# A change to a kernel

A Trainium2 kernel in raw Bass. Each change is traced through the code before it is run; then its result is given, and at the end why.

## The kernel

This version passes the check below. Parts that the changes do not touch are left out, as marked.

~~~python
from contextlib import ExitStack, contextmanager
import concourse.bass as bass
from concourse import mybir
F32 = mybir.dt.float32
BF16 = mybir.dt.bfloat16
F16 = mybir.dt.float16
I32 = mybir.dt.int32
U32 = mybir.dt.uint32
ALU = mybir.AluOpType
ACT = mybir.ActivationFunctionType
AX_X = mybir.AxisListType.X
RMAX = bass.bass_isa.ReduceOp.max
P = 128
EPS = 1e-5
CHUNK = 5
GT = 8
UP = 256.0
PARTS = ((0, 0), (0, 1), (1, 0))
SLOTS = 4
def held(eng, passed, sem, value):
    eng.wait_ge(sem, value)
    if not isinstance(value, int):
        eng.sem_inc(passed, 1)
class Chain:
    def __init__(self, eng, sem, passed):
        self.eng, self.sem, self.passed = eng, sem, passed
        self.base = 0
        self.n = 0
    def __call__(self, ins):
        ins.then_inc(self.sem, 1)
        self.n += 1
        held(self.eng, self.passed, self.sem, self.base + self.n)
    @contextmanager
    def loop(self, trips, per):
        start = self.n
        with self.eng.Fori(0, trips) as i:
            self.base, self.n = i * per + start, 0
            yield i
            assert self.n == per, (self.n, per)
        self.base, self.n = 0, start + trips * per
def gps_layer(nc, x, src, dst, gW, gb, ggamma, gbeta, wqkv, bqkv, ng, nb, wfc1, bfc1, wfc2, bfc2,
              Wr, br, lng, lnb, W1, b1, W2, b2, out):
    N, D = x.shape
    NE = src.shape[0]
    E, _, H = W1.shape
    HID = wfc1.shape[1]
    K = D // P
    KM = HID // P
    KH = H // P
    T = -(-N // P)
    LAST = N - (T - 1) * P
    NC = T // CHUNK
    G = -(-NE // (P * GT))
    EG = P * GT
    EL = NE - (G - 1) * EG
    EROW, EREM = EL // GT, EL % GT
    HI = 32
    PAD_DST = P * HI + P - 1
    TOPK = 2
    HD = 64
    SCALE = float(HD) ** -0.5
    W = TOPK * N // P + E
    WC = K * H + KH * D
    EARLY = 1
    assert T == NC * CHUNK and D == K * P and 2 * T + 2 == G and G % SLOTS == 0 and G // 2 == T + 1
    table = nc.dram_tensor("h_table", (T * P, D), F32).ap()
    slots = nc.dram_tensor("slot_rows", ((W + 1) * P, D), F32).ap()
    yrows = nc.dram_tensor("expert_rows", (W * P, D), F32).ap()
    with ExitStack() as ctx:
        ctx.enter_context(nc.allow_non_contiguous_dma("index lists of eight edges a partition"))
        def sb(name, shape, dt=F32):
            return ctx.enter_context(nc.sbuf_tensor(name, shape, dt))
        def sem(name):
            return ctx.enter_context(nc.semaphore(name))
# ... lines 75 to 78 left out
        def room(cols):
            a = cursor[0]
            cursor[0] += cols
            assert cursor[0] <= E * WC
            return wall[:, a:a + cols]
# ... lines 84 to 112 left out
        NV = 2 * K + KM + K + 2 * E * K + E * KH
# ... lines 114 to 124 left out
        iota_f = sb("iota_f", [P, P])
        iota_b = sb("iota_b", [P, P], BF16)
        iotap = sb("iotap", [P, 1])
        before = sb("before", [P, P])
        ones = sb("ones", [P, P])
        zeros = room(512)
# ... lines 131 to 172 left out
        r1 = sb("r1", [P, T])
        r2 = sb("r2", [P, T])
# ... lines 175 to 183 left out
        tl = sb("tl", [P, 4, E])
        tl_i = sb("tl_i", [P, E], I32)
        pos_i = sb("pos_i", [P, TOPK, T], I32)
        tile_f = sb("tile_f", [P, W + 1])
        tile_e = sb("tile_e", [P, W + 1], I32)
        acc_flat = acc[:, :, :].rearrange("p t d -> p (t d)")
        c2 = [0]
        def late(cols):
            a = c2[0]
            c2[0] += cols
            assert c2[0] <= (T + 1) * D
            return acc_flat[:, a:a + cols]
        xe = late(D)
        xeT_f = late(D)
        xeT = [late(D // 2).bitcast(F16) for _ in range(2)]
        b2t = late(2 * D).rearrange("p (s d) -> p s d", s=2)
        h_f = late(H)
        h_pair = [late(H // 2).bitcast(F16) for _ in range(2)]
        bcol = late(KH)
        ys = late(D)
        gcol = late(2 * K)
        y1 = wall[:, 0:T * D].rearrange("p (t d) -> p t d", t=T)
        y2 = wall[:, T * D:2 * T * D].rearrange("p (t d) -> p t d", t=T)
        bank = [ctx.enter_context(nc.psum_tensor(f"bank{i}", [P, 512], F32)) for i in range(8)]
        w1e = wall[:, :].rearrange("p (e c) -> p e c", e=E)
        wpair = wall[:, :].bitcast(F16).rearrange("p (n h) -> p n h", h=2)
        NFC = (K * HID + KM * D) // 1024
        CC = 1024
        split_hi = [x2T[:, 4 * b:4 * b + 4, :].rearrange("p u d -> p (u d)").bitcast(F16) for b in range(2)]
        passed = sem("passed")
# ... lines 214 to 223 left out
        slots_zeroed = sem("slots_zeroed")
# ... lines 225 to 288 left out
        rows_routed = sem("rows_routed")
        xe_in = sem("xe_in")
        bias_in = sem("bias_in")
# ... lines 292 to 298 left out
        xe_transposed = sem("xe_transposed")
        xeT_ready = sem("xeT_ready")
        up_done = sem("up_done")
        activated = sem("activated")
        hidden_hi = sem("hidden_hi")
        hidden_lo = sem("hidden_lo")
        down_done = sem("down_done")
        y_ready = sem("y_ready")
# ... lines 307 to 312 left out
        def _(sp):
            sp.wait_ge(cleared, 3)
            sp.dma_start(xn[:, 0:T - 1, :], x[0:(T - 1) * P, :].rearrange("(t p) d -> p t d", p=P)).then_inc(x_in, 16)
            sp.dma_start(xn[0:LAST, T - 1, :], x[(T - 1) * P:N, :]).then_inc(x_in, 16)
            for buf, vec in ((dst_i, dst), (src_i[:, :], src)):
                v = buf[:, 0:G * GT].rearrange("p (g j) -> p g j", j=GT)
                sp.dma_start(v[:, 0:G - 1, :], vec[0:(G - 1) * EG].rearrange("(g p j) -> p g j", p=P, j=GT)).then_inc(edges_in, 16)
                sp.dma_start(v[0:EROW, G - 1, :], vec[(G - 1) * EG:(G - 1) * EG + EROW * GT].rearrange("(p j) -> p j", j=GT)).then_inc(edges_in, 16)
                sp.dma_start(v[EROW:EROW + 1, G - 1, 0:EREM], vec[NE - EREM:NE].rearrange("(p j) -> p j", p=1)).then_inc(edges_in, 16)
            sp.dma_start(gW_s, gW.rearrange("(k p) n -> p k n", p=P)).then_inc(weights_in, 16)
            sp.dma_start(wqkv_s, wqkv.rearrange("(k p) n -> p k n", p=P)).then_inc(weights_in, 16)
            sp.dma_start(wfc1_s, wfc1.rearrange("(k p) n -> p k n", p=P)).then_inc(weights_in, 16)
            sp.dma_start(wfc2_s, wfc2.rearrange("(k p) n -> p k n", p=P)).then_inc(weights_in, 16)
            sp.dma_start(wr_s[:, :, :], Wr.rearrange("(k p) n -> p k n", p=P)).then_inc(weights_in, 16)
            def load_expert(e, done):
                sp.dma_start(w1e[:, e, 0:K * H].rearrange("p (k n) -> p k n", k=K),
                             W1[e].rearrange("(k p) n -> p k n", p=P)).then_inc(done, 16)
                sp.dma_start(w1e[:, e, K * H:WC].rearrange("p (k n) -> p k n", k=KH),
                             W2[e].rearrange("(k p) n -> p k n", p=P)).then_inc(done, 16)
            for e in range(EARLY):
                load_expert(e, early_in)
            sp.wait_ge(consts, 1)
            sp.dma_start(slots.rearrange("(w p) d -> p w d", p=P),
                         zeros[:, 0:D].unsqueeze(1).to_broadcast([P, W + 1, D])).then_inc(slots_zeroed, 16)
            for c in range(NC):
                sp.wait_ge(table_ready, c + 1)
                sp.dma_start(table[c * CHUNK * P:(c + 1) * CHUNK * P, :].rearrange("(t p) d -> p t d", p=P),
                             acc[:, c * CHUNK:(c + 1) * CHUNK, :]).then_inc(table_stored, 16)
            sp.dma_start(xtile[:, 0, :], x[0:P, :]).then_inc(xtile_in, 16)
            with sp.Fori(0, T - 2) as t:
                held(sp, passed, xtile_in, 16 * t + 16)
                held(sp, passed, mix_added, t + 1)
                sp.dma_start(xtile[:, (t + 1) % 2, :], x[bass.ds((t + 1) * P, P), :]).then_inc(xtile_in, 16)
            sp.wait_ge(xtile_in, 16 * (T - 1))
            sp.wait_ge(mix_added, T - 1)
            sp.dma_start(xtile[0:LAST, (T - 1) % 2, :], x[(T - 1) * P:N, :]).then_inc(xtile_in, 16)
            sp.wait_ge(aggregated, 1)
            sp.wait_ge(mix_added, T + 1)
            sp.wait_ge(idx_ready, G + 1)
            sp.wait_ge(slots_zeroed, 16)
            for e in range(EARLY, E):
                load_expert(e, late_in)
            sp.wait_ge(rows_routed, 16 * TOPK * T)
            sp.sem_inc(xe_transposed, 1)
            with sp.Fori(0, W) as w:
                held(sp, passed, xe_transposed, w + 1)
                sp.dma_start(xe, slots[bass.ts(w, P), :]).then_inc(xe_in, 16)
                e = sp.value_load(tile_e[0:1, bass.ds(w, 1)], min_val=0, max_val=E - 1)
                held(sp, passed, y_ready, w + 1)
                sp.dma_start(b2t[:, w % 2, :], b2[e, :].partition_broadcast(P)).then_inc(bias_in, 16)
            sp.wait_ge(xe_transposed, W + 1)
            sp.dma_start(xe, slots[W * P:(W + 1) * P, :]).then_inc(xe_in, 16)
            for c in range(NC):
                a = c * CHUNK
                n = CHUNK if c < NC - 1 else CHUNK - 1
                sp.wait_ge(out_ready, c + 1)
                sp.dma_start(out[a * P:(a + n) * P, :].rearrange("(t p) d -> p t d", p=P), xn[:, a:a + n, :]).then_inc(out_stored, 16)
            sp.dma_start(out[(T - 1) * P:N, :], xn[0:LAST, T - 1, :]).then_inc(out_stored, 16)
            sp.wait_ge(out_stored, 16 * (NC + 1))
        @block.gpsimd
        def _(pool):
# ... lines 374 to 379 left out
            g.memset(acc[:, T, :], 0.0).then_inc(cleared, 1)
            pool.wait_ge(extremes, 1)
            g.partition_all_reduce(gall[:, :, :].rearrange("p a g -> p (a g)"), gm[:, :, :].rearrange("p a g -> p (a g)"), P, RMAX).then_inc(extremes_all, 1)
            pool.sem_inc(halves_summed, 2 * SLOTS)
            pool.wait_ge(edges_in, 96)
            g.tensor_copy(idx_s[0][:, :], src_i[:, 0:GT]).then_inc(idx_ready, 1)
            pool.wait_ge(table_stored, 16 * NC)
            def gather(g_, slot, turn_before):
                held(pool, passed, halves_summed, 2 * g_ + 2)
                held(pool, passed, idx_ready, g_ + 1)
                for j in range(GT):
                    g.indirect_dma_start(ring[:, slot * GT + j, :], None, table,
                                         bass.IndirectOffsetOnAxis(ap=idx_s[slot][:, j:j + 1].bitcast(U32), axis=0)).then_inc(gathered[slot], 16)
                    if j == GT // 2 - 1:
                        if turn_before is not None:
                            held(pool, passed, gathered[slot - 1], turn_before * (16 * GT))
                            pool.sem_inc(groups_ready, 1)
                        g.tensor_copy(idx_s[(slot + 1) % SLOTS][:, :], src_i[:, bass.ds((g_ + 1) * GT, GT)]).then_inc(idx_ready, 1)
            gather(0, 0, None)
            TURNS = (G - 1) // SLOTS
# ... lines 400 to 402 left out
            for g_ in range(SLOTS * TURNS + 1, G):
                gather(g_, g_ % SLOTS, TURNS + 1)
            pool.wait_ge(gathered[(G - 1) % SLOTS], G // SLOTS * (16 * GT))
            pool.sem_inc(groups_ready, 1)
            pool.wait_ge(windows_known, 1)
            wide = pool.value_load(wide_i[0:1, 0:1], min_val=0, max_val=1)
            with pool.If(wide):
                pool.wait_ge(groups_added, G + 1)
                g.dma_start(acc[:, 0:T, :], table.rearrange("(t p) d -> p t d", p=P)).then_inc(wide_reloaded, 16)
                pool.wait_ge(idx_ready, G + 1)
                pool.sem_inc(wide_summed, 1)
                with pool.Fori(0, G) as q:
                    held(pool, passed, wide_summed, q * T + 1)
                    g.tensor_copy(idx_s[0][:, :], src_i[:, bass.ds(q * GT, GT)]).then_inc(wide_idx, 1)
                    held(pool, passed, wide_idx, q + 1)
                    for j in range(GT):
                        g.indirect_dma_start(ring[:, j, :], None, table,
                                             bass.IndirectOffsetOnAxis(ap=idx_s[0][:, j:j + 1].bitcast(U32), axis=0)).then_inc(wide_gathered, 16)
            pool.wait_ge(x3_ready, NC)
            pool.wait_ge(pos_ready, 1)
            pool.wait_ge(slots_zeroed, 16)
            for t in range(T):
                n = P if t < T - 1 else LAST
                for j in range(TOPK):
                    g.indirect_dma_start(slots, bass.IndirectOffsetOnAxis(ap=pos_i[0:n, j, t:t + 1].bitcast(U32), axis=0),
                                         acc[0:n, t, :], None).then_inc(rows_routed, 16)
            with pool.Fori(0, W) as w:
                held(pool, passed, y_ready, w + (TOPK + 1))
                g.dma_start(yrows[bass.ts(w, P), :], ys).then_inc(y_stored, 16)
            pool.wait_ge(y_stored, 16 * W)
            for t in range(T):
                n = P if t < T - 1 else LAST
                for j, y in enumerate((y1, y2)):
                    g.indirect_dma_start(y[0:n, t, :], None, yrows,
                                         bass.IndirectOffsetOnAxis(ap=pos_i[0:n, j, t:t + 1].bitcast(U32), axis=0)).then_inc(picked[t // CHUNK], 16)
        @block.scalar
        def _(act):
# ... lines 440 to 442 left out
            for r, mat in ((VLG, lng), (VLB, lnb)):
                act.dma_start(vrow[r:r + E * K, :], mat.rearrange("e (k p) -> (e k) p", p=P)).then_inc(vrows_in, 16)
            act.dma_start(vrow[VB1:VB1 + E * KH, :], b1.rearrange("e (k p) -> (e k) p", p=P)).then_inc(vrows_in, 16)
            act.dma_start(bqkv_s[0:1, :], bqkv.unsqueeze(0)).then_inc(rows_in, 16)
            act.dma_start(bfc2_s[0:1, :], bfc2.unsqueeze(0)).then_inc(rows_in, 16)
            act.dma_start(br_s[:, :], br.unsqueeze(0)).then_inc(rows_in, 16)
            for buf, vec in ((gb_b, gb), (gg_b, ggamma), (gbe_b, gbeta)):
                act.dma_start(buf[:, :], vec.partition_broadcast(P)).then_inc(bcast_in, 16)
            act.wait_ge(vcol_ps, 1)
            s.activation(vcol[:, :], bank[7][:, 0:NV], ACT.Copy).then_inc(vcol_ok, 1)
            act.wait_ge(wT_ps, 1)
            s.activation(gWT, bank[6][:, :].rearrange("p (k n) -> p k n", k=K), ACT.Copy).then_inc(wT_ok, 1)
            act.wait_ge(wT_ps, 2)
            s.activation(wqT, bank[7][:, :].rearrange("p (k n) -> p k n", k=K), ACT.Copy).then_inc(wT_ok, 1)
            for c in range(NC):
                act.wait_ge(var_ready, c + 1)
# ... lines 459 to 462 left out
            for c in range(NFC):
                a = slice(c * CC, (c + 1) * CC)
                if c:
                    act.wait_ge(fc_split, c)
                s.activation(wfc_hi[0], wfc[:, a], ACT.Copy, scale=UP).then_inc(fc_hi, 1)
                act.wait_ge(fc_lo, c + 1)
                s.activation(wfc_pair[:, a, 0], wfc_hi[0], ACT.Copy).then_inc(fc_split, 1)
            act.sem_inc(xs_used, 1)
            with act.Fori(0, T) as t:
                held(act, passed, xs_used, t + 1)
                s.activation(xs, xn[:, t, :], ACT.Copy).then_inc(xs_ready, 1)
                held(act, passed, xT_ps, t + 1)
                s.activation(xT_s, bank[2][:, 0:D].rearrange("p (k n) -> p k n", k=K), ACT.Copy).then_inc(xT_ready, 1)
                held(act, passed, h_ps, t + 1)
                s.activation(acc[:, t, :], bank[4][:, 0:D], ACT.Copy).then_inc(h_ready, 1)
# ... lines 478 to 499 left out
            def mixer_activate(t):
                held(act, passed, fc1_ps, t + 1)
                held(act, passed, fc1_lo, t + 1)
                for m in range(KM):
                    ins = s.activation(h1_f[:, m * P:(m + 1) * P], bank[2 + m // 4][:, m % 4 * P:(m % 4 + 1) * P], ACT.Gelu,
                                       bias=vcol[:, VF1 + m:VF1 + m + 1], scale=1.0 / UP)
                ins.then_inc(fc1_act, 1)
                held(act, passed, fc1_act, t + 1)
            mixer_activate(0)
            s.activation(h1[0], h1_f, ACT.Copy).then_inc(fc1_hi, 1)
            with act.Fori(0, T - 1) as i:
                mixer_activate(i + 1)
                held(act, passed, fc2_ps, i + 1)
                s.activation(h1[0], h1_f, ACT.Copy).then_inc(fc1_hi, 1)
            act.wait_ge(var_ready, NC + 3)
            s.activation(std[:, :], var[:, :], ACT.Sqrt).then_inc(std_ready, 1)
            for c in range(NC):
# ... lines 517 to 538 left out
                act.wait_ge(lg_ps, c + 1)
                s.activation(lg[:, a, :], bank[4][:, 0:CHUNK * E].rearrange("p (t e) -> p t e", t=CHUNK), ACT.Copy).then_inc(lg_ready, 1)
            act.wait_ge(rt_dve, 1)
            s.activation(pr[:, :, :], lg[:, :, :], ACT.Exp).then_inc(rt_act, 1)
# ... lines 543 to 545 left out
            with act.Fori(0, E * WC // CC // 2) as i:
                for b in range(2):
                    c = 2 * i + b
                    s.activation(split_hi[b], wall[:, bass.ts(c, CC)], ACT.Copy, scale=UP).then_inc(split_cast, 1)
                for b in range(2):
                    c = 2 * i + b
                    held(act, passed, split_low, c + 2)
                    s.activation(wpair[:, bass.ts(c, CC), 0], split_hi[b], ACT.Copy).then_inc(weights_split, 1)
                held(act, passed, weights_split, 2 * i + 2)
            b1_cols = vcol[:, VB1:VB1 + E * KH].rearrange("p (e k) -> p e k", k=KH)
            act.wait_ge(rows_routed, 16 * TOPK * T)
            act.sem_inc(hidden_lo, 1)
            def activate(w):
                e = act.value_load(tile_e[0:1, bass.ds(w, 1)], min_val=0, max_val=E - 1)
                s.activation(bcol, b1_cols[:, e, :], ACT.Copy).then_inc(act_step, 1)
                held(act, passed, act_step, w + 1)
                held(act, passed, up_done, w + 1)
                held(act, passed, hidden_lo, w + 1)
                for m in range(KH):
                    ins = s.activation(h_f[:, m * P:(m + 1) * P], bank[m // 4][:, m % 4 * P:(m % 4 + 1) * P], ACT.Gelu,
                                       bias=bcol[:, m:m + 1], scale=1.0 / UP)
                ins.then_inc(activated, 1)
                held(act, passed, activated, w + 1)
            activate(0)
            s.activation(h_pair[0], h_f, ACT.Copy).then_inc(hidden_hi, 1)
            with act.Fori(0, W - 1) as i:
                activate(i + 1)
                held(act, passed, down_done, i + 1)
                s.activation(h_pair[0], h_f, ACT.Copy).then_inc(hidden_hi, 1)
        @block.tensor
        def _(pe):
            t_ = nc.tensor
            mm = t_.matmul
            def blocks(bk, n=K):
                return bank[bk][:, 0:n * P].rearrange("p (k n) -> p k n", k=n)
# ... lines 581 to 597 left out
            def histogram(b):
                for h in range(2):
                    held(pe, passed, onehot_made, 2 * b + h + 1)
                    for j in range(GT):
                        ins = mm(bank[1][:, HI:2 * HI], hot_lo[h][:, j, :], hot_hi[h][:, j, :], start=False, stop=False, skip_group_check=True)
                    ins.then_inc(onehot_used, 1)
# ... lines 604 to 657 left out
            def group(g):
                held(pe, passed, groups_ready, g + 1)
                held(pe, passed, groups_added, g + 1)
                half = GT // 2
                for h in range(2):
                    held(pe, passed, hot_ready, 2 * g + h + 1)
                    for j in range(half):
                        ins = mm(bank[0][:, 0:D], hot[h][:, j, :], ring[:, g % SLOTS * GT + (h * half + j), :],
                                 start=(h == 0 and j == 0), stop=(h == 1 and j == half - 1))
                    ins.then_inc(halves_summed, 1)
# ... lines 668 to 684 left out
            def mixer_up(t):
                held(pe, passed, hn_ready, t + 1)
                for k in range(K):
                    ins = t_.transpose(bank[4][:, k * P:(k + 1) * P], hn_s[:, k * P:(k + 1) * P], ident[:, :])
                ins.then_inc(hnT_ps, 1)
            def mixer_hidden(t):
                held(pe, passed, hnT_ready, t + 1)
                if not isinstance(t, int) or t > 0:
                    held(pe, passed, fc1_act, t)
                for m in range(KM):
                    n = 0
                    for k in range(K):
                        for wh, xh in PARTS:
                            n += 1
                            ins = mm(bank[2 + m // 4][:, m % 4 * P:(m % 4 + 1) * P], fc1_pair[:, k, m * P:(m + 1) * P, wh],
                                     hnT[xh][:, k * P:(k + 1) * P], start=(n == 1), stop=(n == K * len(PARTS)))
                ins.then_inc(fc1_ps, 1)
            def mixer_down(t):
                held(pe, passed, fc1_lo, t + 2)
                held(pe, passed, mix_added, t + 1)
                for m in range(KM):
                    for wh, xh in PARTS:
                        mm(bank[5][:, 0:D], h1[xh][:, m * P:(m + 1) * P], fc2_pair[:, m, :, wh], start=(m == 0 and wh == 0 and xh == 0), stop=False)
                mm(bank[5][:, 0:D], ones[0:1, :], bfc2_s[0:1, :], start=False, stop=True).then_inc(fc2_ps, 1)
# ... lines 709 to 752 left out
            taken = tmpr.rearrange("p t e -> p (t e)")
            mm(bank[2][:, 0:T * E], before[:, :], taken, start=True, stop=True).then_inc(rt_pe, 1)
            mm(bank[3][:, 0:T * E], ones[:, :], taken, start=True, stop=True).then_inc(rt_pe, 1)
            def transpose_rows(w):
                held(pe, passed, xe_in, 16 * w + 16)
                for k in range(K):
                    ins = t_.transpose(bank[6][:, k * P:(k + 1) * P], xe[:, k * P:(k + 1) * P], ident[:, :])
                ins.then_inc(xe_transposed, 1)
            pairs = wpair.rearrange("p (e n) h -> p e n h", e=E)
            def up(w):
                e = pe.value_load(tile_e[0:1, bass.ds(w, 1)], min_val=0, max_val=E - 1)
                held(pe, passed, xeT_ready, w + 1)
                if not isinstance(w, int):
                    held(pe, passed, activated, w)
                for m in range(KH):
                    n = 0
                    for k in range(K):
                        for wh, xh in PARTS:
                            n += 1
                            c = k * H + m * P
                            ins = mm(bank[m // 4][:, m % 4 * P:(m % 4 + 1) * P], pairs[:, e, c:c + P, wh],
                                     xeT[xh][:, k * P:(k + 1) * P], start=(n == 1), stop=(n == K * len(PARTS)))
                ins.then_inc(up_done, 1)
            def down(w):
                e = pe.value_load(tile_e[0:1, bass.ds(w, 1)], min_val=0, max_val=E - 1)
                held(pe, passed, hidden_lo, w + 2)
                held(pe, passed, y_ready, w + TOPK)
                n = 0
                for m in range(KH):
                    for wh, xh in PARTS:
                        n += 1
                        c = K * H + m * D
                        ins = mm(bank[7][:, 0:D], h_pair[xh][:, m * P:(m + 1) * P], pairs[:, e, c:c + D, wh],
                                 start=(n == 1), stop=(n == KH * len(PARTS)))
                ins.then_inc(down_done, 1)
            pe.wait_ge(weights_split, E * WC // CC)
            transpose_rows(0)
            up(0)
            transpose_rows(1)
            with pe.Fori(0, W - 1) as i:
                up(i + 1)
                transpose_rows(i + 2)
                down(i)
            down(W - 1)
        @block.vector
        def _(dve):
            v = nc.vector
# ... lines 800 to 807 left out
            v.tensor_scalar(before[:, :], iota_f[:, :], iotap[:, :], None, ALU.is_gt)
            v.tensor_scalar(ident[:, :], iota_f[:, :], iotap[:, :], None, ALU.is_equal).then_inc(consts, 1)
            def statistics(n, inv_n=1.0 / D):
                me, ve, mo, vo = (st[:, 0:n, q] for q in (1, 2, 4, 5))
                v.tensor_tensor(small[:, 0, 0:n], me, mo, ALU.add)
                v.tensor_tensor(small[:, 1, 0:n], me, mo, ALU.subtract)
                step(v.tensor_tensor(small[:, 2, 0:n], ve, vo, ALU.add))
                v.tensor_scalar(mean[:, 0:n], small[:, 0, 0:n], 0.5, None, ALU.mult)
                v.scalar_tensor_tensor(small[:, 3, 0:n], small[:, 1, 0:n], 0.25, small[:, 1, 0:n], ALU.mult, ALU.mult)
                step(v.tensor_scalar(small[:, 2, 0:n], small[:, 2, 0:n], inv_n, EPS, ALU.mult, ALU.add))
                v.tensor_tensor(var[:, 0:n], small[:, 2, 0:n], small[:, 3, 0:n], ALU.add).then_inc(var_ready, 1)
            def normalise(dest, source, n):
                for u in range(n):
                    ins = v.tensor_scalar(dest[:, u, :], source[:, u, :], mean[:, u:u + 1], rstd[:, u:u + 1],
                                          ALU.subtract, ALU.mult)
                return ins
# ... lines 824 to 839 left out
            dve.wait_ge(rows_in, 48)
            v.tensor_scalar(bfc2_s[0:1, :], bfc2_s[0:1, :], UP, None, ALU.mult).then_inc(fc_bias, 1)
            dve.wait_ge(x_in, 32)
            for c in range(NC):
# ... lines 844 to 917 left out
            def window_hot(g, h):
                held(dve, passed, halves_summed, 2 * SLOTS + 2 * g + h - 1)
                v.tensor_tensor(hot[h], lo_f[:, g, h * (GT // 2):(h + 1) * (GT // 2)].unsqueeze(2).to_broadcast([P, GT // 2, P]),
                                iota_f[:, :].unsqueeze(1).to_broadcast([P, GT // 2, P]), ALU.is_equal).then_inc(hot_ready, 1)
            def window_hots(g):
                for h in range(2):
                    window_hot(g, h)
            def add_window(g):
                held(dve, passed, halves_summed, 2 * SLOTS + 2 * g + 2)
                held(dve, passed, groups_added, g + 1)
                b = dve.value_load(blk_i[0:1, bass.ds(g, 1)], min_val=0, max_val=T - 1)
                v.scalar_tensor_tensor(acc[:, b, :], bank[0][:, 0:D], mhi[:, bass.ds(g, 1)], acc[:, b, :], ALU.mult, ALU.add)
                v.scalar_tensor_tensor(acc[:, b + 1, :], bank[0][:, 0:D], mlo[:, bass.ds(g, 1)], acc[:, b + 1, :],
                                       ALU.mult, ALU.add).then_inc(groups_added, 1)
# ... lines 932 to 944 left out
            def normal_tile(t):
                v.tensor_scalar(hn_s, xn[:, t, :], mean[:, bass.ds(t, 1)], rstd[:, bass.ds(t, 1)], ALU.subtract, ALU.mult).then_inc(hn_ready, 1)
            def split_tile(t, last=False):
                held(dve, passed, hnT_ps, t + 1)
                for k in range(K):
                    ins = v.tensor_scalar(hnT_f[:, k * P:(k + 1) * P], bank[4][:, k * P:(k + 1) * P],
                                          vcol[:, VNG + k:VNG + k + 1], vcol[:, VNB + k:VNB + k + 1], ALU.mult, ALU.add)
                step(ins)
                step(v.tensor_copy(hnT[0], hnT_f))
                v.tensor_tensor(hnT[1], hnT_f, hnT[0], ALU.subtract).then_inc(hnT_ready, 1)
            def low_hidden(t):
                held(dve, passed, fc1_hi, t + 1)
                v.tensor_tensor(h1[1], h1_f, h1[0], ALU.subtract).then_inc(fc1_lo, 1)
            def add_mixer(t):
                held(dve, passed, fc2_ps, t + 1)
                step(v.scalar_tensor_tensor(xn[:, t, :], bank[5][:, 0:D], 1.0 / UP, xn[:, t, :], ALU.mult, ALU.add))
                held(dve, passed, xtile_in, 16 * t + 16)
                v.tensor_tensor(xn[:, t, :], xn[:, t, :], xtile[:, t % 2, :], ALU.add).then_inc(mix_added, 1)
# ... lines 963 to 1027 left out
            def graph_branch(c):
                tiles = range(c * CHUNK, (c + 1) * CHUNK)
                for t in tiles:
                    ins = v.scalar_tensor_tensor(acc[:, t, :], acc[:, t, :], mean[:, t:t + 1], gg_b[:, :], ALU.subtract, ALU.mult)
                step(ins)
                for t in tiles:
                    ins = v.scalar_tensor_tensor(acc[:, t, :], acc[:, t, :], rstd[:, t:t + 1], gbe_b[:, :], ALU.mult, ALU.add)
                step(ins)
                a = slice(c * CHUNK, (c + 1) * CHUNK)
                step(v.scalar_tensor_tensor(xn[:, a, :], acc[:, a, :], 0.0, xn[:, a, :], ALU.max, ALU.add))
# ... lines 1038 to 1050 left out
            def second_scales(c):
                a = slice(c * CHUNK, (c + 1) * CHUNK)
                dve.wait_ge(std_ready, NC + 4 + 2 * c)
                step(v.reciprocal(scale2[:, a], std[:, a]))
                v.scalar_tensor_tensor(bias2[:, a], mean2[:, a], -1.0, scale2[:, a], ALU.mult, ALU.mult)
                step(v.tensor_tensor(raw2[:, a], raw2[:, a], scale2[:, a], ALU.mult))
                step(v.tensor_tensor(raw2[:, a], raw2[:, a], scale2[:, a], ALU.mult))
                v.tensor_scalar(var_b[:, a], raw2[:, a], EPS, None, ALU.add).then_inc(var_ready, 1)
            def third_scales(c):
                a = slice(c * CHUNK, (c + 1) * CHUNK)
                dve.wait_ge(std_ready, NC + 5 + 2 * c)
                v.reciprocal(scale3[:, a], std_b[:, a]).then_inc(scale3_ready, 1)
# ... lines 1063 to 1073 left out
            def per_tile(a):
                return a[:, :].unsqueeze(2).to_broadcast([P, T, E])
            io8 = iota_f[:, 0:E].unsqueeze(1).to_broadcast([P, T, E])
            step(v.tensor_reduce(r1[:, :], lg[:, :, :], AX_X, ALU.max))
            v.tensor_tensor(lg[:, :, :], lg[:, :, :], per_tile(r1), ALU.subtract).then_inc(rt_dve, 1)
            dve.wait_ge(rt_act, 1)
            step(v.tensor_reduce(r1[:, :], pr[:, :, :], AX_X, ALU.add))
            step(v.reciprocal(r1[:, :], r1[:, :]))
            step(v.tensor_tensor(pr[:, :, :], pr[:, :, :], per_tile(r1), ALU.mult))
            def largest(mask, top):
                step(v.tensor_reduce(top[:, :], pr[:, :, :], AX_X, ALU.max))
                step(v.tensor_tensor(tmpr, pr[:, :, :], per_tile(top), ALU.is_lt))
                step(v.scalar_tensor_tensor(tmpr, tmpr, float(E), io8, ALU.mult, ALU.add))
                step(v.tensor_reduce(r2[:, :], tmpr, AX_X, ALU.min))
                step(v.tensor_tensor(mask[:, :, :], io8, per_tile(r2), ALU.is_equal))
# ... lines 1089 to 1115 left out
                step(v.tensor_tensor(m[:, :, :], m[:, :, :], pos, ALU.mult))
                step(v.tensor_reduce(r1[:, :], m[:, :, :], AX_X, ALU.add))
                step(v.tensor_copy(pos_i[:, j, :], r1[:, :]))
            step(v.tensor_scalar(tile_f[:, :], iota_f[:, 0:W + 1], tl[:, 3, 1:2], None, ALU.is_ge))
            for e in range(2, E):
                step(v.scalar_tensor_tensor(tile_f[:, :], iota_f[:, 0:W + 1], tl[:, 3, e:e + 1], tile_f[:, :], ALU.is_ge, ALU.add))
            v.tensor_copy(tile_e[:, :], tile_f[:, :]).then_inc(pos_ready, 1)
            dve.wait_ge(pos_ready, 1)
            with dve.Fori(0, E * WC // CC // 2) as i:
                for b in range(2):
                    c = 2 * i + b
                    held(dve, passed, split_cast, c + 1)
                    v.scalar_tensor_tensor(wpair[:, bass.ts(c, CC), 1], wall[:, bass.ts(c, CC)], UP, split_hi[b], ALU.mult, ALU.subtract).then_inc(split_low, 1)
            lg_cols = vcol[:, VLG:VLG + E * K].rearrange("p (e k) -> p e k", k=K)
            lb_cols = vcol[:, VLB:VLB + E * K].rearrange("p (e k) -> p e k", k=K)
            dve.wait_ge(rows_routed, 16 * TOPK * T)
            def expert_input(w):
                e = dve.value_load(tile_e[0:1, bass.ds(w, 1)], min_val=0, max_val=E - 1)
                v.tensor_copy(gcol[:, 0:K], lg_cols[:, e, :])
                step(v.tensor_copy(gcol[:, K:2 * K], lb_cols[:, e, :]))
                held(dve, passed, xe_transposed, w + 2)
                for dest in (xeT[0], xeT_f):
                    for q in range(K):
                        ins = v.tensor_scalar(dest[:, q * P:(q + 1) * P], bank[6][:, q * P:(q + 1) * P], gcol[:, q:q + 1],
                                              gcol[:, K + q:K + q + 1], ALU.mult, ALU.add)
                step(ins)
                v.tensor_tensor(xeT[1], xeT_f, xeT[0], ALU.subtract).then_inc(xeT_ready, 1)
            def low_part(w):
                held(dve, passed, hidden_hi, w + 1)
                v.tensor_tensor(h_pair[1], h_f, h_pair[0], ALU.subtract).then_inc(hidden_lo, 1)
            def finish_tile(w, first=False):
                held(dve, passed, down_done, w + 1)
                held(dve, passed, bias_in, 16 * w + 16)
                if not first:
                    held(dve, passed, y_stored, 16 * w)
                v.scalar_tensor_tensor(ys, bank[7][:, 0:D], 1.0 / UP, b2t[:, w % 2, :], ALU.mult, ALU.add).then_inc(y_ready, 1)
            dve.sem_inc(y_ready, TOPK)
            expert_input(0)
            expert_input(1)
            low_part(0)
            expert_input(2)
            finish_tile(0, True)
            low_part(1)
            with step.loop(W - 2, 2) as i:
                expert_input(i + 3)
                finish_tile(i + 1)
                low_part(i + 2)
            finish_tile(W - 1)
            for c in range(NC):
                a = slice(c * CHUNK, (c + 1) * CHUNK)
                dve.wait_ge(picked[c], 16 * TOPK * CHUNK)
                for y, wc in ((y1, w1c), (y2, w2c)):
                    v.tensor_tensor(y[:, a, :], y[:, a, :], wc[:, a].unsqueeze(2).to_broadcast([P, CHUNK, D]), ALU.mult)
                step(v.tensor_copy(r1[:, 0:1], r2[:, 0:1]))
                step(v.tensor_tensor(xn[:, a, :], xn[:, a, :], y1[:, a, :], ALU.add))
                v.tensor_tensor(xn[:, a, :], xn[:, a, :], y2[:, a, :], ALU.add).then_inc(out_ready, 1)
INS = ['x', 'src', 'dst', 'L0_gnn_W', 'L0_gnn_b', 'L0_gnn_gamma', 'L0_gnn_beta', 'L0_mix_w_qkv', 'L0_mix_b_qkv',
       'L0_mix_norm_g', 'L0_mix_norm_b', 'L0_mix_w_fc1', 'L0_mix_b_fc1', 'L0_mix_w_fc2', 'L0_mix_b_fc2',
       'L0_ffn_Wr', 'L0_ffn_br', 'L0_ffn_ln_g', 'L0_ffn_ln_b', 'L0_ffn_W1', 'L0_ffn_b1', 'L0_ffn_W2', 'L0_ffn_b2']
def kernel(**inputs):
# ... lines 1176 to 1180 left out
    for name in INS:
        a = np.ascontiguousarray(inputs[name])
        arrays[f"in_{name}"] = a
        args.append(nc.dram_tensor(f"in_{name}", a.shape, mybir.dt.from_np(a.dtype), kind="ExternalInput").ap())
    args.append(nc.dram_tensor("out_x", inputs["x"].shape, F32, kind="ExternalOutput").ap())
# ... lines 1186 to 1189 left out
~~~

## The check

Each version is built for the chip and then run in the instruction-level simulator with its race detector on. The run must end, and the outputs must be finite and agree with the reference within bounds. A version can fail by a data race, a semaphore race, a deadlock, NaN or inf, wrong values, a read of memory that it has not written, or a refusal by the build. The simulator fills memory that was never written with NaN and refuses most reads of bytes that still belong to an earlier tile.

## Change 1, to the kernel above

~~~diff
--- before.py
+++ after.py
@@ -16,6 +16,7 @@
 GT = 8
 UP = 256.0
 PARTS = ((0, 0), (0, 1), (1, 0))
+AHEAD = 2
 SLOTS = 4
 def held(eng, passed, sem, value):
     eng.wait_ge(sem, value)
@@ -64,7 +65,7 @@
     EARLY = 1
     assert T == NC * CHUNK and D == K * P and 2 * T + 2 == G and G % SLOTS == 0 and G // 2 == T + 1
     table = nc.dram_tensor("h_table", (T * P, D), F32).ap()
-    slots = nc.dram_tensor("slot_rows", ((W + 1) * P, D), F32).ap()
+    slots = nc.dram_tensor("slot_rows", (W * P, D), F32).ap()
     yrows = nc.dram_tensor("expert_rows", (W * P, D), F32).ap()
     with ExitStack() as ctx:
         ctx.enter_context(nc.allow_non_contiguous_dma("index lists of eight edges a partition"))
@@ -184,8 +185,8 @@
         tl = sb("tl", [P, 4, E])
         tl_i = sb("tl_i", [P, E], I32)
         pos_i = sb("pos_i", [P, TOPK, T], I32)
-        tile_f = sb("tile_f", [P, W + 1])
-        tile_e = sb("tile_e", [P, W + 1], I32)
+        tile_f = sb("tile_f", [P, W])
+        tile_e = sb("tile_e", [P, W], I32)
         acc_flat = acc[:, :, :].rearrange("p t d -> p (t d)")
         c2 = [0]
         def late(cols):
@@ -195,10 +196,10 @@
             return acc_flat[:, a:a + cols]
         xe = late(D)
         xeT_f = late(D)
-        xeT = [late(D // 2).bitcast(F16) for _ in range(2)]
+        xeT = [[late(D // 2).bitcast(F16) for _ in range(2)] for _ in range(2)]
         b2t = late(2 * D).rearrange("p (s d) -> p s d", s=2)
-        h_f = late(H)
-        h_pair = [late(H // 2).bitcast(F16) for _ in range(2)]
+        h_f = [late(H) for _ in range(2)]
+        h_pair = [[late(H // 2).bitcast(F16) for _ in range(2)] for _ in range(2)]
         bcol = late(KH)
         ys = late(D)
         gcol = late(2 * K)
@@ -333,7 +334,7 @@
                 load_expert(e, early_in)
             sp.wait_ge(consts, 1)
             sp.dma_start(slots.rearrange("(w p) d -> p w d", p=P),
-                         zeros[:, 0:D].unsqueeze(1).to_broadcast([P, W + 1, D])).then_inc(slots_zeroed, 16)
+                         zeros[:, 0:D].unsqueeze(1).to_broadcast([P, W, D])).then_inc(slots_zeroed, 16)
             for c in range(NC):
                 sp.wait_ge(table_ready, c + 1)
                 sp.dma_start(table[c * CHUNK * P:(c + 1) * CHUNK * P, :].rearrange("(t p) d -> p t d", p=P),
@@ -352,16 +353,26 @@
             sp.wait_ge(slots_zeroed, 16)
             for e in range(EARLY, E):
                 load_expert(e, late_in)
-            sp.wait_ge(rows_routed, 16 * TOPK * T)
-            sp.sem_inc(xe_transposed, 1)
-            with sp.Fori(0, W) as w:
-                held(sp, passed, xe_transposed, w + 1)
+            def load_rows(w):
                 sp.dma_start(xe, slots[bass.ts(w, P), :]).then_inc(xe_in, 16)
+            def load_bias(w):
                 e = sp.value_load(tile_e[0:1, bass.ds(w, 1)], min_val=0, max_val=E - 1)
+                if not isinstance(w, int) or w:
+                    held(sp, passed, bias_in, 16 * w)
                 held(sp, passed, y_ready, w + 1)
                 sp.dma_start(b2t[:, w % 2, :], b2[e, :].partition_broadcast(P)).then_inc(bias_in, 16)
-            sp.wait_ge(xe_transposed, W + 1)
-            sp.dma_start(xe, slots[W * P:(W + 1) * P, :]).then_inc(xe_in, 16)
+            sp.wait_ge(rows_routed, 16 * TOPK * T)
+            load_rows(0)
+            for w in range(1, 3):
+                sp.wait_ge(xe_transposed, w)
+                load_rows(w)
+            load_bias(0)
+            with sp.Fori(0, W - 3) as w:
+                held(sp, passed, xe_transposed, w + 3)
+                load_rows(w + 3)
+                load_bias(w + 1)
+            for w in range(W - 2, W):
+                load_bias(w)
             for c in range(NC):
                 a = c * CHUNK
                 n = CHUNK if c < NC - 1 else CHUNK - 1
@@ -427,7 +438,7 @@
                     g.indirect_dma_start(slots, bass.IndirectOffsetOnAxis(ap=pos_i[0:n, j, t:t + 1].bitcast(U32), axis=0),
                                          acc[0:n, t, :], None).then_inc(rows_routed, 16)
             with pool.Fori(0, W) as w:
-                held(pool, passed, y_ready, w + (TOPK + 1))
+                held(pool, passed, y_ready, w + (AHEAD + 1))
                 g.dma_start(yrows[bass.ts(w, P), :], ys).then_inc(y_stored, 16)
             pool.wait_ge(y_stored, 16 * W)
             for t in range(T):
@@ -554,24 +565,24 @@
                 held(act, passed, weights_split, 2 * i + 2)
             b1_cols = vcol[:, VB1:VB1 + E * KH].rearrange("p (e k) -> p e k", k=KH)
             act.wait_ge(rows_routed, 16 * TOPK * T)
-            act.sem_inc(hidden_lo, 1)
-            def activate(w):
+            def activate(w, a):
                 e = act.value_load(tile_e[0:1, bass.ds(w, 1)], min_val=0, max_val=E - 1)
                 s.activation(bcol, b1_cols[:, e, :], ACT.Copy).then_inc(act_step, 1)
                 held(act, passed, act_step, w + 1)
-                held(act, passed, up_done, w + 1)
+                held(act, passed, up_done, w + AHEAD + 1)
                 held(act, passed, hidden_lo, w + 1)
                 for m in range(KH):
-                    ins = s.activation(h_f[:, m * P:(m + 1) * P], bank[m // 4][:, m % 4 * P:(m % 4 + 1) * P], ACT.Gelu,
+                    ins = s.activation(h_f[a][:, m * P:(m + 1) * P], bank[2 * a + m // 4][:, m % 4 * P:(m % 4 + 1) * P], ACT.Gelu,
                                        bias=bcol[:, m:m + 1], scale=1.0 / UP)
                 ins.then_inc(activated, 1)
-                held(act, passed, activated, w + 1)
-            activate(0)
-            s.activation(h_pair[0], h_f, ACT.Copy).then_inc(hidden_hi, 1)
-            with act.Fori(0, W - 1) as i:
-                activate(i + 1)
-                held(act, passed, down_done, i + 1)
-                s.activation(h_pair[0], h_f, ACT.Copy).then_inc(hidden_hi, 1)
+                held(act, passed, activated, w + AHEAD + 1)
+                held(act, passed, down_done, w + 1)
+                s.activation(h_pair[a][0], h_f[a], ACT.Copy).then_inc(hidden_hi, 1)
+            for w in range(2):
+                activate(w, w)
+            with act.Fori(0, W // 2 - 1) as i:
+                for a in range(2):
+                    activate(2 * i + (2 + a), a)
         @block.tensor
         def _(pe):
             t_ = nc.tensor
@@ -755,45 +766,72 @@
             mm(bank[3][:, 0:T * E], ones[:, :], taken, start=True, stop=True).then_inc(rt_pe, 1)
             def transpose_rows(w):
                 held(pe, passed, xe_in, 16 * w + 16)
+                if not isinstance(w, int) or w:
+                    held(pe, passed, xeT_ready, w)
                 for k in range(K):
                     ins = t_.transpose(bank[6][:, k * P:(k + 1) * P], xe[:, k * P:(k + 1) * P], ident[:, :])
                 ins.then_inc(xe_transposed, 1)
             pairs = wpair.rearrange("p (e n) h -> p e n h", e=E)
-            def up(w):
-                e = pe.value_load(tile_e[0:1, bass.ds(w, 1)], min_val=0, max_val=E - 1)
-                held(pe, passed, xeT_ready, w + 1)
-                if not isinstance(w, int):
-                    held(pe, passed, activated, w)
+            def up_steps(w, a, e):
                 for m in range(KH):
                     n = 0
                     for k in range(K):
                         for wh, xh in PARTS:
                             n += 1
                             c = k * H + m * P
-                            ins = mm(bank[m // 4][:, m % 4 * P:(m % 4 + 1) * P], pairs[:, e, c:c + P, wh],
-                                     xeT[xh][:, k * P:(k + 1) * P], start=(n == 1), stop=(n == K * len(PARTS)))
-                ins.then_inc(up_done, 1)
-            def down(w):
-                e = pe.value_load(tile_e[0:1, bass.ds(w, 1)], min_val=0, max_val=E - 1)
-                held(pe, passed, hidden_lo, w + 2)
-                held(pe, passed, y_ready, w + TOPK)
+                            ins = mm(bank[2 * a + m // 4][:, m % 4 * P:(m % 4 + 1) * P], pairs[:, e, c:c + P, wh],
+                                     xeT[a][xh][:, k * P:(k + 1) * P], start=(n == 1), stop=(n == K * len(PARTS)))
+                            if m == KH - 1 and n == K * len(PARTS):
+                                ins.then_inc(up_done, 1)
+                            yield
+            def down_steps(w, a, e):
                 n = 0
                 for m in range(KH):
                     for wh, xh in PARTS:
                         n += 1
                         c = K * H + m * D
-                        ins = mm(bank[7][:, 0:D], h_pair[xh][:, m * P:(m + 1) * P], pairs[:, e, c:c + D, wh],
+                        ins = mm(bank[4 + a][:, 0:D], h_pair[a][xh][:, m * P:(m + 1) * P], pairs[:, e, c:c + D, wh],
                                  start=(n == 1), stop=(n == KH * len(PARTS)))
-                ins.then_inc(down_done, 1)
+                        if n == KH * len(PARTS):
+                            ins.then_inc(down_done, 1)
+                        yield
+            def expert_of(w):
+                return pe.value_load(tile_e[0:1, bass.ds(w, 1)], min_val=0, max_val=E - 1)
+            def hold_up(w):
+                held(pe, passed, xeT_ready, w + 1)
+                held(pe, passed, activated, w + 1)
+            def hold_down(w):
+                held(pe, passed, hidden_lo, w + AHEAD + 1)
+                held(pe, passed, y_ready, w + 1)
+            def up_and_down(w, a):
+                e_up, e_down = expert_of(w), expert_of(w - AHEAD)
+                hold_up(w)
+                hold_down(w - AHEAD)
+                down = down_steps(w - AHEAD, a, e_down)
+                for n, _ in enumerate(up_steps(w, a, e_up)):
+                    if n % 2:
+                        next(down)
+                for _ in down:
+                    pass
+            def alone(steps):
+                for _ in steps:
+                    pass
             pe.wait_ge(weights_split, E * WC // CC)
             transpose_rows(0)
-            up(0)
-            transpose_rows(1)
-            with pe.Fori(0, W - 1) as i:
-                up(i + 1)
-                transpose_rows(i + 2)
-                down(i)
-            down(W - 1)
+            for w in range(AHEAD):
+                transpose_rows(w + 1)
+                hold_up(w)
+                alone(up_steps(w, w, expert_of(w)))
+            with pe.Fori(0, W // 2 - 2) as i:
+                for a in range(2):
+                    transpose_rows(2 * i + (3 + a))
+                    up_and_down(2 * i + (2 + a), a)
+            transpose_rows(W - 1)
+            for w in range(W - 2, W):
+                up_and_down(w, w % 2)
+            for w in range(W - 2, W):
+                hold_down(w)
+                alone(down_steps(w, w % 2, expert_of(w)))
         @block.vector
         def _(dve):
             v = nc.vector
@@ -1116,9 +1154,9 @@
                 step(v.tensor_tensor(m[:, :, :], m[:, :, :], pos, ALU.mult))
                 step(v.tensor_reduce(r1[:, :], m[:, :, :], AX_X, ALU.add))
                 step(v.tensor_copy(pos_i[:, j, :], r1[:, :]))
-            step(v.tensor_scalar(tile_f[:, :], iota_f[:, 0:W + 1], tl[:, 3, 1:2], None, ALU.is_ge))
+            step(v.tensor_scalar(tile_f[:, :], iota_f[:, 0:W], tl[:, 3, 1:2], None, ALU.is_ge))
             for e in range(2, E):
-                step(v.scalar_tensor_tensor(tile_f[:, :], iota_f[:, 0:W + 1], tl[:, 3, e:e + 1], tile_f[:, :], ALU.is_ge, ALU.add))
+                step(v.scalar_tensor_tensor(tile_f[:, :], iota_f[:, 0:W], tl[:, 3, e:e + 1], tile_f[:, :], ALU.is_ge, ALU.add))
             v.tensor_copy(tile_e[:, :], tile_f[:, :]).then_inc(pos_ready, 1)
             dve.wait_ge(pos_ready, 1)
             with dve.Fori(0, E * WC // CC // 2) as i:
@@ -1129,44 +1167,58 @@
             lg_cols = vcol[:, VLG:VLG + E * K].rearrange("p (e k) -> p e k", k=K)
             lb_cols = vcol[:, VLB:VLB + E * K].rearrange("p (e k) -> p e k", k=K)
             dve.wait_ge(rows_routed, 16 * TOPK * T)
-            def expert_input(w):
+            def expert_input(w, a):
                 e = dve.value_load(tile_e[0:1, bass.ds(w, 1)], min_val=0, max_val=E - 1)
                 v.tensor_copy(gcol[:, 0:K], lg_cols[:, e, :])
                 step(v.tensor_copy(gcol[:, K:2 * K], lb_cols[:, e, :]))
-                held(dve, passed, xe_transposed, w + 2)
-                for dest in (xeT[0], xeT_f):
-                    for q in range(K):
-                        ins = v.tensor_scalar(dest[:, q * P:(q + 1) * P], bank[6][:, q * P:(q + 1) * P], gcol[:, q:q + 1],
-                                              gcol[:, K + q:K + q + 1], ALU.mult, ALU.add)
+                held(dve, passed, xe_transposed, w + 1)
+                held(dve, passed, up_done, w + 1)
+                for q in range(K):
+                    ins = v.tensor_scalar(xeT_f[:, q * P:(q + 1) * P], bank[6][:, q * P:(q + 1) * P], gcol[:, q:q + 1],
+                                          gcol[:, K + q:K + q + 1], ALU.mult, ALU.add)
                 step(ins)
-                v.tensor_tensor(xeT[1], xeT_f, xeT[0], ALU.subtract).then_inc(xeT_ready, 1)
-            def low_part(w):
+                step(v.tensor_copy(xeT[a][0], xeT_f))
+                v.tensor_tensor(xeT[a][1], xeT_f, xeT[a][0], ALU.subtract).then_inc(xeT_ready, 1)
+            def low_part(w, a):
                 held(dve, passed, hidden_hi, w + 1)
-                v.tensor_tensor(h_pair[1], h_f, h_pair[0], ALU.subtract).then_inc(hidden_lo, 1)
-            def finish_tile(w, first=False):
-                held(dve, passed, down_done, w + 1)
+                v.tensor_tensor(h_pair[a][1], h_f[a], h_pair[a][0], ALU.subtract).then_inc(hidden_lo, 1)
+            def finish_tile(w, a):
+                held(dve, passed, down_done, w + AHEAD + 1)
                 held(dve, passed, bias_in, 16 * w + 16)
-                if not first:
+                if not isinstance(w, int) or w:
                     held(dve, passed, y_stored, 16 * w)
-                v.scalar_tensor_tensor(ys, bank[7][:, 0:D], 1.0 / UP, b2t[:, w % 2, :], ALU.mult, ALU.add).then_inc(y_ready, 1)
-            dve.sem_inc(y_ready, TOPK)
-            expert_input(0)
-            expert_input(1)
-            low_part(0)
-            expert_input(2)
-            finish_tile(0, True)
-            low_part(1)
-            with step.loop(W - 2, 2) as i:
-                expert_input(i + 3)
-                finish_tile(i + 1)
-                low_part(i + 2)
-            finish_tile(W - 1)
+                v.scalar_tensor_tensor(ys, bank[4 + a][:, 0:D], 1.0 / UP, b2t[:, w % 2, :], ALU.mult, ALU.add).then_inc(y_ready, 1)
+            for free in (up_done, activated, hidden_lo, down_done, y_ready):
+                dve.sem_inc(free, AHEAD)
+            expert_input(0, 0)
+            expert_input(1, 1)
+            expert_input(2, 0)
+            low_part(0, 0)
+            expert_input(3, 1)
+            low_part(1, 1)
+            finish_tile(0, 0)
+            expert_input(4, 0)
+            low_part(2, 0)
+            with step.loop(W // 2 - 3, 6) as i:
+                for b in range(2):
+                    a = 1 - b
+                    finish_tile(2 * i + (1 + b), a)
+                    expert_input(2 * i + (5 + b), a)
+                    low_part(2 * i + (3 + b), a)
+            finish_tile(W - 5, 1)
+            expert_input(W - 1, 1)
+            low_part(W - 3, 1)
+            for w in range(W - 2, W):
+                finish_tile(w - 2, w % 2)
+                low_part(w, w % 2)
+            for w in range(W - 2, W):
+                finish_tile(w, w % 2)
             for c in range(NC):
                 a = slice(c * CHUNK, (c + 1) * CHUNK)
                 dve.wait_ge(picked[c], 16 * TOPK * CHUNK)
                 for y, wc in ((y1, w1c), (y2, w2c)):
-                    v.tensor_tensor(y[:, a, :], y[:, a, :], wc[:, a].unsqueeze(2).to_broadcast([P, CHUNK, D]), ALU.mult)
-                step(v.tensor_copy(r1[:, 0:1], r2[:, 0:1]))
+                    ins = v.tensor_tensor(y[:, a, :], y[:, a, :], wc[:, a].unsqueeze(2).to_broadcast([P, CHUNK, D]), ALU.mult)
+                step(ins)
                 step(v.tensor_tensor(xn[:, a, :], xn[:, a, :], y1[:, a, :], ALU.add))
                 v.tensor_tensor(xn[:, a, :], xn[:, a, :], y2[:, a, :], ALU.add).then_inc(out_ready, 1)
 INS = ['x', 'src', 'dst', 'L0_gnn_W', 'L0_gnn_b', 'L0_gnn_gamma', 'L0_gnn_beta', 'L0_mix_w_qkv', 'L0_mix_b_qkv',
~~~

### Trace

1. Inventory of the diff, in order.
- `AHEAD = 2` is new.
- `slots`, `tile_f`, `tile_e` and the zeroing DMA shrink from W+1 to W.
- `late` pieces: `xeT`, `h_f` and `h_pair` become double.
- SP: `load_rows` and `load_bias`, with new counts on `xe_transposed` and `bias_in`.
- Pool: the `y_ready` offset is renamed.
- ACT: `activate(w, a)` uses banks 2a and 2a+1; the seeding of `hidden_lo` moves away.
- PE: up uses banks 2a, 2a+1; down uses bank 4+a; their matmuls interleave.
- DVE: seeds five semaphores by 2; new `expert_input`, `low_part` and `finish_tile` order; `step.loop(W // 2 - 3, 6)`.
- Tail: the `r1` copy used as a fence is removed.

2. Sizes. `gWT` is a D×D transpose filling 512 columns of bank 6 with k=K, so K·D = 512, K=2, D=256. T is an odd multiple of 5 from `2T+2 == G`, `G % 4 == 0`. The old `late` sum is 256+256+256+512+2H+KH+256+4. Even at H=512 it is 2568 columns, above T=5's 1536, so T≥15. The new sum adds 256+2H. At H=512 it is 3848 against 4096 for T=15. H=1024 would need 5900 and so T≥25. N and H come from inputs that are not printed; the assert in `late` guards this at build. No contradiction shows.

3. Dropping tile W. Who still reads it? `expert_input` ends at W-1, `load_rows` ends at (W-4)+3 = W-1, `transpose_rows` ends at W-1. Routing needs at most floor(2N/P + E·127/128) tiles, which is within W. Nothing names index W.

4. Loop totals, assuming W even.
- ACT: 2 + 2(W/2-1) = W tiles.
- PE: ups 0, 1, then 2..W-3 in the loop, then W-2, W-1; downs 0..W-5, W-4, W-3, then W-2, W-1. Transposes are 0, 1, 2, then 3..W-2, then W-1.
- DVE: loop finishes 1..W-6, inputs 5..W-2, lows 3..W-4; the tail does finish W-5, input W-1, low W-3, then finishes W-4, W-3 and lows W-2, W-1, then the last two finishes.

All complete. With W odd, ACT would handle W-1 tiles and the kernel would stall. W = 2N//P + E has no printed parity, so this remains an input condition; `finish_tile(W - 5, 1)` is consistent only with even W.

5. Chain count. `expert_input` has three `step` calls: the second gcol copy, the last `tensor_scalar`, and the `xeT[a][0]` copy. Two per iteration give 6, matching `step.loop(..., 6)` and its assert.

6. Can `next(down)` run dry? Up yields KH·2·3 = 6KH times; odd n occurs 3KH times. Down yields KH·3 = 3KH times. Exactly 3KH `next` calls succeed, and the final `for _ in down` ends the generator. `down_done` is attached before the last yield.

7. Seeded counts. After up(w), `up_done` is w+3.
- ACT waits w+AHEAD+1 = w+3, right.
- `expert_input(w)` waits w+1, that is up(w-2), the last reader of `xeT[a]`.
- `hold_up(w)` waits `activated` w+1, that is activate(w-2), the last reader of banks 2a, 2a+1.
- `activate(w)` waits `hidden_lo` w+1 = low(w-2), freeing `h_f[a]`, and `down_done` w+1 = down(w-2), freeing `h_pair[a]`.
- `hold_down(w)` waits `hidden_lo` w+3 = low(w), and `y_ready` w+1 = finish(w-2), freeing bank 4+a.
- `finish_tile(w)` waits `down_done` w+3.

8. Could a seed from DVE and an increment from another engine meet the same wait unordered? The seeds precede `expert_input(0)` on DVE. PE's first `up_done` needs `xeT_ready` ≥ 1, so it follows every seed; ACT's first `activated` follows PE's up(0); the first down follows low(0). `hidden_lo` and `y_ready` now come from DVE alone. Every foreign increment is therefore behind the seed.

9. First trips for deadlock.
- DVE does EI0, EI1; PE does T0, T1 (`xeT_ready` 1), up0, T2 (2), up1. EI2 has T2 and `up_done` 3.
- T3 waits `xeT_ready` 3, given by EI2. low0 needs ACT tile 0, whose `down_done` ≥ 1 is seeded.
- PE up2/down0 needs EI2, activated 3, hidden_lo 3: met. EI3 needs T3 and up1; low1 follows; finish0 needs `down_done` 3 from down0.
- T4 follows up2/down0 with `xeT_ready` 4, and EI4 follows T4. low2 needs ACT tile 2: up2, low0, down0, all done.

10. Middle trip: finish(w), EI(w+4), low(w+2). finish(w) needs down(w), which runs with up(w+2); those need EI(w+2) and low(w), earlier. EI(w+4) needs T(w+4), which needs EI(w+3), earlier, and SP rows w+4. SP issues those in trip w+1 after `load_bias(w+1)`, whose `y_ready` w+2 is finish(w-1). Bias w is loaded once finish(w-2) is done. No cycle. At the end, low(W-1) needs up(W-1)/down(W-3), behind low(W-3): met.

11. Single buffers.
- `xe`: `load_rows(w)` waits `xe_transposed` ≥ w (loop: w+3 for rows w+3), so one DMA is in flight on `xe_in`.
- `bias_in`: the new wait for 16w keeps one load in flight; the Trainium skill's DMA page says two in flight on one semaphore can meet a wait early, and this closes that.
- Bank 6: T(w) waits `xeT_ready` w, which is the end of EI(w-1).
- `ys`: finish(w) waits `y_stored` 16w; Pool waits w+3 = finish(w).
- `bcol`: rewritten only after `activated` w+AHEAD+1 of the previous tile.

12. Same-engine order on DVE. The vector page warns that adjacent DVE read-after-write is stale without a wait. `xeT_f` is stepped before the copy and the copy is stepped before the subtract. The next `xeT_f` write follows later stepped gcol copies. In the tail, `step(ins)` waits for the y2 multiply; the y1 multiply was issued before it on the strict FIFO, and the following add has the wait.

13. Banks against earlier phases. Banks 2 and 3 (`rt_pe` results) are read by DVE before `pos_ready`; up(1) needs `xeT_ready` 2, later on DVE. Bank 4 (`lg`) is read by ACT before its expert tiles; down(0) needs low(0), behind ACT's `hidden_hi`. The PSUM page states that a start flag clears a whole bank's bits in the written quadrants; interleaved up and down groups sit in different banks, and within a bank each m group ends before the next starts.

14. `late` grows over more of `acc`. SP, ACT and DVE each wait `rows_routed` 16·TOPK·T before writing there. `tile_e` loads: SP through `rows_routed`; PE through `weights_split`, behind `split_low`, behind `pos_ready`. Operands stay legal: fp32 PSUM reads by ACT and DVE, fp16 operands in SBUF.

15. Weighing. No certain fault appears. The riskiest new access is up(w) overwriting banks 2a, 2a+1 while ACT may read them, closed by `held(pe, passed, activated, w + 1)`. What remains open is the parity of W and the `late` total, both fixed by unprinted shapes; the expected result is a pass.

Verdict before the run: it passes the check (chance of passing: 83 in 100).

### Result

The version passed the check.

## Why change 1 passed

A near version failed with a semaphore race:

~~~text
SemaphoreRace: DVE (I-6322) waits for semaphore $181 bias_in >= 864, which can be met by SP (I-185) (incremented it to 864) and also by SP (I-202) (incremented it to 880): on hardware the wait may pass after either.
~~~

From that version to this one:

~~~diff
--- before.py
+++ after.py
@@ -358,16 +358,20 @@
             def load_bias(w):
                 e = sp.value_load(tile_e[0:1, bass.ds(w, 1)], min_val=0, max_val=E - 1)
+                if not isinstance(w, int) or w:
+                    held(sp, passed, bias_in, 16 * w)
                 held(sp, passed, y_ready, w + 1)
                 sp.dma_start(b2t[:, w % 2, :], b2[e, :].partition_broadcast(P)).then_inc(bias_in, 16)
             sp.wait_ge(rows_routed, 16 * TOPK * T)
             load_rows(0)
-            sp.wait_ge(xe_transposed, 1)
-            load_rows(1)
-            with sp.Fori(0, W - 2) as w:
-                held(sp, passed, xe_transposed, w + 2)
-                load_rows(w + 2)
+            for w in range(1, 3):
+                sp.wait_ge(xe_transposed, w)
+                load_rows(w)
+            load_bias(0)
+            with sp.Fori(0, W - 3) as w:
+                held(sp, passed, xe_transposed, w + 3)
+                load_rows(w + 3)
+                load_bias(w + 1)
+            for w in range(W - 2, W):
                 load_bias(w)
-            load_bias(W - 2)
-            load_bias(W - 1)
             for c in range(NC):
                 a = c * CHUNK
~~~

The place closest to breaking is the bias load in `load_bias`. `b2t` has two halves, and `y_ready` is seeded with `AHEAD` = 2, so `held(sp, passed, y_ready, w + 1)` lets load w go once finish(w-2) is done. That frees the half but says nothing about load w-1, which only finish(w-1) waits for. Two loads could then be in flight on `bias_in`.

The near version lacked `held(sp, passed, bias_in, 16 * w)`. Its message shows DVE waiting for `bias_in >= 864` = 16·53 + 16, the wait of finish(53), while SP's increments to 864 (load 53) and to 880 (load 54) could both meet it. With the added wait, load 54 is issued only after `bias_in` reaches 16·54 = 864, so one load is in flight.

The rule is in the message and on the DMA skill page: two DMAs in flight on one semaphore can satisfy a wait before the first has landed.

The other SP lines of the near diff only peel the first trip off the loop: the row and bias loads keep the same order and the same `xe_transposed` and `y_ready` waits, and load 0 takes the integer w = 0 that skips the new wait. They do not order one bias load after another.

In the kernel before the change, the `y_ready` and `xe_transposed` holds stood around the load without a `bias_in` wait. Its `y_ready` was seeded by `TOPK` = 2, so there too the `y_ready` hold of load w waited for finish(w-2).

On a chip. No chip run of this version is shown, and a pass in the simulator leaves that open.

The trace in hindsight. The forecast was right. Step 11 decided it: "the new wait for 16w keeps one load in flight" is the line the near version lacked, with the same reason as the message. Step 15 instead named banks 2a and 2a+1 as the riskiest access, closed by a line that does hold.

Step 10 is sound: `load_bias(w + 1)` waits `y_ready` w+2, finish(w-1). Step 5's three steps per input give 6, and step 6's 3KH pulls match.

Step 2 took H as 512 or 1024 without a printed value, and step 4 took W even; the pass settles the `late` total and that the tile loops cover every tile.

To carry over. When a double-buffered DMA stream is released by a consumer count that runs two tiles ahead, check separately that its one completion semaphore cannot have a second load in flight together with the first at a wait that counts only the first, since a free buffer half does not show that the previous load has landed.
